# A change to a kernel

A Trainium2 kernel in Tile for eight cores. Each change is traced through the code before it is run; then its result is given, and at the end why.

## The inputs

From the reference program:

~~~python
kernel_name = 'mk_hybrid_d1_jaxref_r8_ab27fc'
~~~

The reference program's inputs, by name, type and shape, before any split over the cores:

~~~text
L0_attn_a_x: bfloat16 [8, 512, 128]
L0_attn_a_W_in: bfloat16 [128, 256]
L0_attn_a_b_in: bfloat16 [256]
L0_attn_a_W_gate: bfloat16 [128, 256]
L0_attn_a_b_gate: bfloat16 [256]
L0_attn_a_conv_w: bfloat16 [256, 1, 4]
L0_attn_a_conv_b: bfloat16 [256]
L0_attn_a_A_log: bfloat16 [256, 16]
L0_attn_a_D_skip: bfloat16 [256]
L0_attn_a_W_delta: bfloat16 [256, 256]
L0_attn_a_b_delta: bfloat16 [256]
L0_attn_a_W_B: bfloat16 [256, 16]
L0_attn_a_W_C: bfloat16 [256, 16]
L0_attn_a_W_out: bfloat16 [256, 128]
L0_attn_a_b_out: bfloat16 [128]
L0_attn_b_w_qkv: bfloat16 [128, 384]
L0_attn_b_b_qkv: bfloat16 [384]
L0_attn_b_w_out: bfloat16 [128, 128]
L0_attn_b_b_out: bfloat16 [128]
L0_ffn_wg: bfloat16 [8, 128]
L0_ffn_bg: bfloat16 [8]
L0_ffn_Wgate: bfloat16 [8, 512, 128]
L0_ffn_Wup: bfloat16 [8, 512, 128]
L0_ffn_Wdown: bfloat16 [8, 128, 512]
~~~

## The kernel

This version passes the check below. Lines that stand in the diff are not repeated here, as marked.

~~~python
from contextlib import ExitStack
import numpy as np
import ml_dtypes
from concourse import mybir
F32, BF, HF = mybir.dt.float32, mybir.dt.bfloat16, mybir.dt.float16
AF = mybir.ActivationFunctionType
OP = mybir.AluOpType
AX = mybir.AxisListType
NEG = -1e30
# ... lines 10 to 16 stand in the diff
    i = np.arange(256)[None, :] - 64
    inside = (np.abs(i - j) <= 64) & (j % 32 != 0)
    win = np.where(inside, 0.0, NEG)
    bd = np.kron(np.eye(8), np.ones((16, 1)))
    sel = np.kron(np.ones((4, 1)), np.kron(np.eye(4), np.ones((8, 1))))
    hsel = np.kron(np.eye(16), np.ones((8, 1)))
    onehot = np.zeros((128, 16, 128))
    onehot[np.arange(16), np.arange(16)] = 1
    sthot = np.zeros((128, 2, 128))
    for t in range(2):
        for hh in range(8):
            sthot[8 * t + hh, t, 16 * hh : 16 * hh + 16] = 1
    full = np.zeros((128, 4, 512))
    for b in range(4):
        qi = np.arange(128)[:, None] + 128 * b
        kj = np.arange(512)[None, :]
        full[:, b] = np.where((kj % 32 == 0) | (np.abs(qi - kj) <= 64), 0.0, NEG)
    near = [eye, bd, sel, hsel, win, np.where(inside, 1.0, 0.0)]
    far = [onehot.reshape(128, 2048), sthot.reshape(128, 256), full.reshape(128, 2048)]
    return [np.concatenate(t, axis=1).astype(ml_dtypes.bfloat16) for t in (near, far)]
def kernel(tc, ins, outs):
    nc = tc.nc
    I = {k[3:]: v for k, v in ins.items()}
    V, S, G, T, SY = nc.vector, nc.scalar, nc.gpsimd, nc.tensor, nc.sync
    near_np, far_np = _consts()
    near_d = nc.inline_tensor(near_np, name="near")
    far_d = nc.inline_tensor(far_np, name="far")
    with (
        tc.sbuf_pool(name="w", bufs=1) as wp,
        tc.sbuf_pool(name="t", bufs=2) as tp,
        tc.psum_pool(name="ps", bufs=2) as pp,
        tc.psum_pool(name="pw", bufs=3) as pq_,
    ):
        mstack = ExitStack()
        mp = mstack.enter_context(tc.sbuf_pool(name="m", bufs=1))
        tm = mstack.enter_context(tc.sbuf_pool(name="tm", bufs=2))
        def ps(shape=(128, 512), dt=F32):
            return pp.tile(list(shape), dt, name="ps", tag="ps")
        def pw(shape=(128, 2, 512), dt=F32):
            return pq_.tile(list(shape), dt, name="pw", tag="pw")
        def col(h):
            return slice(256 * h, 256 * h + 256)
        x0 = wp.tile([128, 4, 128], BF, name="x0")
        SY.dma_start(out=x0[:], in_=I["attn_a_x"][0, :, :].rearrange("(b p) d -> p b d", p=128))
        near = wp.tile([128, near_np.shape[1]], BF, name="near")
        S.dma_start(out=near[:], in_=near_d[:, :])
        cuts = ((0, 128), (128, 136), (136, 140), (140, 156), (156, 412), (412, 668))
        identb, bd, sel, hsel, win, win01 = (near[:, a:b] for a, b in cuts)
        w_in = wp.tile([128, 256], BF, name="w_in")
        SY.dma_start(out=w_in[:], in_=I["attn_a_W_in"][:, :])
        vrow = wp.tile([10, 128], BF, name="vrow")
# ... lines 68 to 74 stand in the diff
        SY.dma_start(out=w_delta[:], in_=I["attn_a_W_delta"][:, :].rearrange("(k p) n -> p k n", p=128))
        w_bc = wp.tile([128, 2, 32], BF, name="w_bc")
        G.dma_start(out=w_bc[:, :, 0:16], in_=I["attn_a_W_B"][:, :].rearrange("(k p) n -> p k n", p=128))
# ... lines 78 to 89 stand in the diff
        SY.dma_start(out=row[:, 384:392], in_=I["ffn_bg"][:].rearrange("(o d) -> o d", o=1))
        vrow2 = wp.tile([10, 128], BF, name="vrow2")
        SY.dma_start(out=vrow2[0:2, :], in_=I["attn_b_b_qkv"][0:256].rearrange("(k p) -> k p", p=128))
        SY.dma_start(out=vrow2[2:10, :], in_=I["ffn_wg"][:, :])
        ba_out, bb_out, bv_row, bg_row, zrow = row[:, 0:128], row[:, 128:256], row[:, 256:384], row[:, 384:392], row[:, 512:1024]
        w_out = wp.tile([128, 2, 128], BF, name="w_out")
        SY.dma_start(out=w_out[:], in_=I["attn_a_W_out"][:, :].rearrange("(k p) n -> p k n", p=128))
        w_qkv = wp.tile([128, 384], BF, name="w_qkv")
        SY.dma_start(out=w_qkv[:], in_=I["attn_b_w_qkv"][:, :])
        w_o = wp.tile([128, 128], BF, name="w_o")
# ... lines 100 to 131 stand in the diff
        sg = mp.tile([128, 2, 512], HF, name="sg")
        delta = mp.tile([128, 2, 512], F32, name="delta")
# ... lines 134 to 149 stand in the diff
        V.tensor_copy(vec[:], p[:])
        b_in, conv_b, b_gate, b_delta, d_skip = (vec[:, 2 * k : 2 * k + 2] for k in range(5))
        for h in range(2):
            transposed(xn0, xT, h)
        for h in range(2):
            c = col(h)
            pz = ps((128, 2, 256))
            for dt in range(2):
                T.matmul(pz[:, dt, :], w_in[:, 128 * dt : 128 * dt + 128], xT[:, c], start=True, stop=True)
# ... lines 159 to 181 stand in the diff
                    for k in range(2):
                        T.matmul(pb[:, b, :], act[:, k, 256 * h + 128 * b : 256 * h + 128 * b + 128], w_bc[:, k, 0:16], start=k == 0, stop=k == 1)
                V.tensor_copy(Btok[:, 2 * h : 2 * h + 2, :], pb[:])
                pu = ps((128, 4, 128), HF)
                for dt in range(2):
# ... lines 187 to 334 stand in the diff
        wgT = wp.tile([128, 8], BF, name="wgT")
# ... lines 336 to 353 stand in the diff
        onehot = far[0:16, 0:2048].rearrange("p (h k) -> p h k", h=16)
        sthot = far[0:16, 2048:2304].rearrange("p (t k) -> p t k", t=2)
        maskfull = far[:, 2304:].rearrange("p (b k) -> p b k", b=4)
        SY.dma_start(out=far[:], in_=far_d[:, :])
        kst = ap.tile([128, 16, 16], HF, name="kst")
        G.memset(kst[:], 0.0)
        vaug = ap.tile([128, 4, 16, 9], BF, name="vaug")
        G.memset(vaug[:, :, :, 8:9], 1.0)
        vst = ap.tile([128, 2, 8, 9], BF, name="vst")
        for t in range(2):
            G.tensor_copy(vst[:, t, :, 8:9], bd.unsqueeze(2))
        bdf = ap.tile([128, 8], F32, name="bdf")
        G.tensor_copy(bdf[:], bd)
        self_ = ap.tile([128, 4], F32, name="self_")
        G.tensor_copy(self_[:], sel)
        onesf16 = ap.tile([16, 1], F32, name="onesf16")
        G.memset(onesf16[:], 1.0)
        xnb = ap.tile([128, 4, 128], HF, name="xnb")
        aT = ap.tile([128, 512], HF, name="aT")
        q = ap.tile([128, 512], HF, name="q")
        kb = ap.tile([128, 512], HF, name="kb")
        kr = ap.tile([128, 4, 512], HF, name="kr")
# ... lines 376 to 414 stand in the diff
                T.matmul(pn[:, m, :], hsel, sq[:, m, :], start=True, stop=True)
            mx2 = ap.tile([16, 2], F32, name="mx2")
            V.reduce_max(mx2[:], pn[:], axis=AX.X)
            big = ap.tile([16, 1], F32, name="big")
            V.tensor_tensor(out=big[:], in0=mx2[:, 0:1], in1=mx2[:, 1:2], op=OP.mult)
            V.tensor_scalar(out=big[:], in0=big[:], scalar1=LIMIT * LIMIT, scalar2=None, op0=OP.is_le)
            pf = ps((1, 1))
            T.matmul(pf[:], big[:], onesf16[:], start=True, stop=True)
            flag = ap.tile([1, 1], mybir.dt.int32, name="flag")
            V.tensor_copy(flag[:], pf[:])
            return flag
        qlo = [max(0, 128 * c - 64) for c in range(4)]
        qhi = [min(512, 128 * c + 192) for c in range(4)]
        on = ap.tile([128, 4, 16, 8], HF, name="on")
        oT = ap.tile([128, 512], HF, name="oT")
        pst = ap.tile([128, 2, 512], BF, name="pst")
        pt_all = ap.tile([128, 4, 16, 256], BF, name="pt_all")
        x3 = wp.tile([128, 4, 128], F32, name="x3")
        xTb2 = wp.tile([128, 512], HF, name="xTb2")
        wr2 = wp.tile([128, 4, 8], HF, name="wr2")
        xn2 = wp.tile([128, 4, 128], HF, name="xn2")
        def strided_scores(shift):
            pss = pw()
            for t in range(2):
                T.matmul(pss[:, t, :], kst[:, 8 * t : 8 * t + 8, :].rearrange("p h k -> p (h k)"), q[:], start=True, stop=shift is None, skip_group_check=True)
                if shift is not None:
                    T.matmul(pss[:, t, :], sthot[:, t, :], shift[:], start=False, stop=True, skip_group_check=True)
            S.activation(pst[:], pss[:], AF.Exp)
        def scores(c, shift):
            n = qhi[c] - qlo[c]
            mo = qlo[c] - (128 * c - 64)
            for g in range(4):
                pe = pw((128, 4, 256))
                if shift is not None:
                    for hf in range(2):
                        T.matmul(
                            pe[:, 2 * hf : 2 * hf + 2, :n], identb, win[:, mo : mo + n].unsqueeze(1).to_broadcast([128, 2, n]),
                            start=True, stop=False, skip_group_check=True,
                        )
                for r in range(4):
                    T.matmul(
                        pe[:, r, :n], kr[32 * g : 32 * g + 32, r, 128 * c : 128 * c + 128], q[32 * g : 32 * g + 32, qlo[c] : qhi[c]],
                        start=shift is None, stop=shift is None, skip_group_check=True,
                    )
# ... lines 459 to 468 stand in the diff
                T.matmul(
                    pO[:, 8 * t : 8 * t + 8, :].rearrange("p h i -> p (h i)"), pst[:, t, 128 * b : 128 * b + 128],
                    vst[:, t, :, :].rearrange("p h i -> p (h i)"), start=t == 0, stop=False, skip_group_check=True,
                )
            for h in range(16):
                o = 128 * b - qlo[b]
                T.matmul(pO[:, h, :], pt_all[:, b, h, o : o + 128], vaug[:, b, h, :], start=False, stop=False, skip_group_check=True)
                if b > 0:
                    o = 128 * b - qlo[b - 1]
                    T.matmul(pO[0:64, h, :], pt_all[:, b - 1, h, o : o + 64], vaug[:, b - 1, h, :], start=False, stop=False, skip_group_check=True)
                if b < 3:
                    T.matmul(pO[64:128, h, :], pt_all[:, b + 1, h, 0:64], vaug[:, b + 1, h, :], start=False, stop=h == 15, skip_group_check=True)
            rc = tp.tile([128, 16, 1], F32, name="rc")
            V.reciprocal(rc[:], pO[:, :, 8:9])
            V.tensor_tensor(out=on[:, b, :, :], in0=pO[:, :, 0:8], in1=rc[:].to_broadcast([128, 16, 8]), op=OP.mult)
        def attn_post(h):
# ... lines 485 to 508 stand in the diff
                for g in range(4):
                    for r in range(4):
                        pm = ps()
                        T.matmul(pm[:], identb, maskfull[:, b, :], start=True, stop=False, skip_group_check=True)
                        T.matmul(
                            pm[:], q[32 * g : 32 * g + 32, 128 * b : 128 * b + 128], kr[32 * g : 32 * g + 32, r, :],
                            start=False, stop=True, skip_group_check=True,
                        )
                        V.reduce_max(mx[:, b, 4 * g + r : 4 * g + r + 1], pm[:], axis=AX.X)
            nm = ap.tile([128, 4, 16], BF, name="nm")
            V.tensor_scalar(out=nm[:], in0=mx[:], scalar1=-1.0, scalar2=None, op0=OP.mult)
            pt = ps((16, 4, 128), BF)
            for b in range(4):
                T.transpose(pt[:, b, :], nm[:, b, :], identb)
# ... lines 523 to 541 stand in the diff
            for h in range(2):
                cc.wait_inc(cc.sems[h], 16, acquire=[every[:, h, :, :]])
                for r in range(8):
                    (SY if r % 2 else S).dma_start(
# ... lines 546 to 548 stand in the diff
~~~

## The check

Each version is built for the chip and then run in the instruction-level simulator with its race detector on. The run must end, and the outputs must be finite and agree with the reference within bounds. A version can fail by a data race, a semaphore race, a deadlock, NaN or inf, wrong values, a read of memory that it has not written, or a refusal by the build. The simulator fills memory that was never written with NaN and refuses most reads of bytes that still belong to an earlier tile. Tile gives a tile its slot at its first write; tiles of one tag take their slots in the order in which the code first writes them, while other ready work may be reordered; a deadlock over slots is found when the kernel is built. The race detector takes semaphore waits and drains, with what follows from them, as order. Queue order serves between TensorE's matmuls and transposes, except in the row-tile case below; on another engine it does not order a compute instruction's write after an earlier compute instruction's read, whatever the distance. It also counts as data races, when nothing orders them, two engines on one PSUM bank and 32-partition quadrant, reads included; two matmuls from different row tiles of one tiling mode into one bank and quadrant; and two Pool instructions in which different Q7 cores both read or both write the same 16 partitions, the cores being counted from each operand's start partition. A wait on an engine's compute instruction covers its earlier compute instructions. Most reads of SBUF or PSUM bytes last written under another tensor's name are refused, padding included.

## Change 1, to the kernel above

~~~diff
--- before.py
+++ after.py
@@ -10,7 +10,8 @@
 SCALE = 8 ** -0.5
 LIMIT = 60.0
 def input_shard_spec():
-    return {"L0_attn_a_x": (("core_a", "core_b", "hbm"), None, None)}
+    every = (("core_a", "core_b", "hbm"), None, None)
+    return {k: every for k in ("L0_attn_a_x", "L0_ffn_Wgate", "L0_ffn_Wup", "L0_ffn_Wdown")}
 def _consts():
     eye = np.eye(128)
     j = np.arange(128)[:, None]
@@ -68,7 +69,7 @@
         for k, nm in enumerate(("b_in", "conv_b", "b_gate", "b_delta", "D_skip")):
             (SY, S)[k % 2].dma_start(out=vrow[2 * k : 2 * k + 2, :], in_=I["attn_a_" + nm][:].rearrange("(k p) -> k p", p=128))
         convw = wp.tile([128, 2, 4], BF, name="convw")
-        G.dma_start(out=convw[:], in_=I["attn_a_conv_w"][:, :, :].rearrange("(k p) o t -> p k (o t)", p=128))
+        S.dma_start(out=convw[:], in_=I["attn_a_conv_w"][:, :, :].rearrange("(k p) o t -> p k (o t)", p=128))
         w_gate = wp.tile([128, 256], BF, name="w_gate")
         SY.dma_start(out=w_gate[:], in_=I["attn_a_W_gate"][:, :])
         w_delta = wp.tile([128, 2, 256], BF, name="w_delta")
@@ -78,12 +79,12 @@
         alog = wp.tile([128, 2, 16], BF, name="alog")
         G.dma_start(out=alog[:], in_=I["attn_a_A_log"][:, :].rearrange("(k p) n -> p k n", p=128))
         G.dma_start(out=w_bc[:, :, 16:32], in_=I["attn_a_W_C"][:, :].rearrange("(k p) n -> p k n", p=128))
-        raw = mp.tile([128, 3, 8, 4, 128], BF, name="raw")
+        raw = mp.tile([128, 3, 4, 128], BF, name="raw")
         for m, nm in enumerate(("ffn_Wgate", "ffn_Wup")):
-            SY.dma_start(out=raw[:, m, :, :, :], in_=I[nm][:, :, :].rearrange("e (k p) d -> p e k d", p=128))
-        SY.dma_start(out=raw[:, 2, :, :, :].rearrange("p e k h -> p e (k h)"), in_=I["ffn_Wdown"][:, :, :].rearrange("e d h -> d e h"))
+            SY.dma_start(out=raw[:, m, :, :], in_=I[nm][0, :, :].rearrange("(k p) d -> p k d", p=128))
+        SY.dma_start(out=raw[:, 2, :, :].rearrange("p k h -> p (k h)"), in_=I["ffn_Wdown"][0, :, :])
         row = wp.tile([1, 1024], BF, name="row")
-        G.memset(row[:], 0.0)
+        V.memset(row[:], 0.0)
         SY.dma_start(out=row[:, 0:128], in_=I["attn_a_b_out"][:].rearrange("(o d) -> o d", o=1))
         SY.dma_start(out=row[:, 128:256], in_=I["attn_b_b_out"][:].rearrange("(o d) -> o d", o=1))
         SY.dma_start(out=row[:, 256:384], in_=I["attn_b_b_qkv"][256:384].rearrange("(o d) -> o d", o=1))
@@ -100,32 +101,46 @@
         SY.dma_start(out=w_o[:], in_=I["attn_b_w_out"][:, :])
         ones = wp.tile([1, 128], BF, name="ones")
         V.memset(ones[:], 1.0)
-        warm = wp.tile([1, 2], F32, name="warm")
-        V.memset(warm[:], 0.0)
-        S.activation(warm[:, 1:2], warm[:, 0:1], AF.Silu)
         neghalf = wp.tile([128, 4], F32, name="neghalf")
         G.memset(neghalf[:], -0.5)
         xz = mp.tile([128, 2, 516], HF, name="xz")
         G.memset(xz[:, :, 0:4], 0.0)
-        def layernorm(x, xn, h):
+        def ln_steps(x, xn, h):
             st = tp.tile([128, 2, 6], F32, name="st")
             mv = tp.tile([128, 2, 2], F32, name="mv")
             rs = tp.tile([128, 2], F32, name="rs")
             for b in range(2):
                 V.bn_stats(st[:, b, :], x[:, 2 * h + b, :])
+            for b in range(2):
                 V.bn_aggr(mv[:, b, :], st[:, b, :])
             V.tensor_scalar(out=rs[:], in0=mv[:, :, 1], scalar1=1e-5, scalar2=None, op0=OP.add)
             G.tensor_tensor(out=rs[:], in0=rs[:], in1=neghalf[:, 0:2], op=OP.pow)
+            yield
             for b in range(2):
                 V.tensor_scalar(
                     out=xn[:, 2 * h + b, :], in0=x[:, 2 * h + b, :], scalar1=mv[:, b, 0:1], scalar2=rs[:, b : b + 1],
                     op0=OP.subtract, op1=OP.mult,
                 )
+            yield
+        def layernorm(x, xn, h):
+            for _ in ln_steps(x, xn, h):
+                pass
+        def turn_steps(xn, o, h):
+            pt = ps((128, 2, 128), HF)
+            for b in range(2):
+                T.transpose(pt[:, b, :], xn[:, 2 * h + b, :], identh[:])
+            yield
+            S.copy(o[:, col(h)], pt[:].rearrange("p b t -> p (b t)"))
+            yield
         def transposed(xn, o, h):
-            pt = ps((128, 2, 128), HF)
-            for b in range(2):
-                T.transpose(pt[:, b, :], xn[:, 2 * h + b, :], identh[:])
-            S.copy(o[:, col(h)], pt[:].rearrange("p b t -> p (b t)"))
+            for _ in turn_steps(xn, o, h):
+                pass
+        def steps(*gens):
+            for g in gens:
+                yield from g
+        def finish(g):
+            for _ in g:
+                pass
         xn0 = mp.tile([128, 4, 128], HF, name="xn0")
         xT = mp.tile([128, 512], HF, name="xT")
         act = mp.tile([128, 2, 512], HF, name="act")
@@ -134,16 +149,24 @@
         u = mp.tile([128, 2, 512], HF, name="u")
         uT = mp.tile([128, 2, 4, 128], HF, name="uT")
         Btok = mp.tile([128, 4, 16], HF, name="Btok")
+        warm = wp.tile([1, 2], F32, name="warm")
+        V.memset(warm[:], 0.0)
+        S.activation(warm[:, 1:2], warm[:, 0:1], AF.Exp)
+        negA = mp.tile([128, 2, 16], F32, name="negA")
+        load = S.activation(negA[:], alog[:], AF.Exp)
+        with tc.issue_after(load.ins):
+            S.activation(warm[:, 1:2], warm[:, 0:1], AF.Silu)
         identh = wp.tile([128, 128], HF, name="identh")
         V.tensor_copy(identh[:], identb)
         layernorm(x0, xn0, 0)
+        layernorm(x0, xn0, 1)
         convf = mp.tile([128, 2, 4], F32, name="convf")
         V.tensor_copy(convf[:], convw[:])
+        V.tensor_scalar(out=negA[:], in0=negA[:], scalar1=-1.0, scalar2=None, op0=OP.mult)
         dgw = mp.tile([128, 2, 5, 128], BF, name="dgw")
         for dt in range(2):
             for k in range(4):
-                V.tensor_scalar(out=dgw[:, dt, k, :], in0=identb, scalar1=convf[:, dt, k : k + 1], scalar2=None, op0=OP.mult)
-        layernorm(x0, xn0, 1)
+                G.tensor_scalar(out=dgw[:, dt, k, :], in0=identb, scalar1=convf[:, dt, k : k + 1], scalar2=None, op0=OP.mult)
         p = ps((128, 10), BF)
         T.transpose(p[:], vrow[:], identb[:10, :10])
         vec = wp.tile([128, 10], F32, name="vec")
@@ -159,23 +182,19 @@
             xc = slice(4 + 256 * h, 260 + 256 * h)
             V.tensor_scalar(out=xz[:, 0, xc], in0=pz[:, 0, :], scalar1=b_in[:, 0:1], scalar2=None, op0=OP.add)
             S.activation(xz[:, 1, xc], pz[:, 1, :], AF.Identity, bias=b_in[:, 1:2])
-            pg = pw()
-            for dt in range(2):
-                T.matmul(pg[:, dt, 0:256], w_gate[:, 128 * dt : 128 * dt + 128], xT[:, c], start=True, stop=True)
-            pc = pw()
+            pc = [pw((128, 256)), pw((128, 256))]
             for dt in range(2):
                 for k in range(4):
-                    T.matmul(pc[:, dt, 0:256], dgw[:, dt, k, :], xz[:, dt, 1 + k + 256 * h : 257 + k + 256 * h], start=k == 0, stop=k == 3)
-                S.activation(sg[:, dt, c], pg[:, dt, 0:256], AF.Silu, bias=b_gate[:, dt : dt + 1])
-                last_silu = S.activation(act[:, dt, c], pc[:, dt, 0:256], AF.Silu, bias=conv_b[:, dt : dt + 1])
+                    T.matmul(pc[dt][:], dgw[:, dt, k, :], xz[:, dt, 1 + k + 256 * h : 257 + k + 256 * h], start=k == 0, stop=k == 3)
+                last_silu = S.activation(act[:, dt, c], pc[dt][:], AF.Silu, bias=conv_b[:, dt : dt + 1])
         with tc.issue_after(last_silu.ins):
             for h in range(2):
                 c = col(h)
-                pd = pw()
+                pd = [pw((128, 256)), ps((128, 256))]
                 for dt in range(2):
                     for k in range(2):
-                        T.matmul(pd[:, dt, 0:256], w_delta[:, k, 128 * dt : 128 * dt + 128], act[:, k, c], start=k == 0, stop=k == 1)
-                    last_soft = S.activation(delta[:, dt, c], pd[:, dt, 0:256], AF.Softplus, bias=b_delta[:, dt : dt + 1])
+                        T.matmul(pd[dt][:], w_delta[:, k, 128 * dt : 128 * dt + 128], act[:, k, c], start=k == 0, stop=k == 1)
+                    last_soft = S.activation(delta[:, dt, c], pd[dt][:], AF.Softplus, bias=b_delta[:, dt : dt + 1])
                     V.tensor_tensor(out=u[:, dt, c], in0=delta[:, dt, c], in1=act[:, dt, c], op=OP.mult)
                 pb = ps((128, 2, 16))
                 for b in range(2):
@@ -187,148 +206,35 @@
                     for b in range(2):
                         T.transpose(pu[:, 2 * dt + b, :], u[:, dt, 256 * h + 128 * b : 256 * h + 128 * b + 128], identh[:])
                 V.tensor_copy(uT[:, :, 2 * h : 2 * h + 2, :], pu[:].rearrange("p (a b) t -> p a b t", a=2))
-        negA = mp.tile([128, 2, 16], F32, name="negA")
+        xg = mp.tile([128, 2, 512], HF, name="xg")
         with tc.issue_after(last_soft.ins):
-            S.activation(negA[:], alog[:], AF.Exp)
-        V.tensor_scalar(out=negA[:], in0=negA[:], scalar1=-1.0, scalar2=None, op0=OP.mult)
+            for dt in range(2):
+                pg = pw((128, 512))
+                T.matmul(pg[:], w_gate[:, 128 * dt : 128 * dt + 128], xT[:], start=True, stop=True)
+                S.activation(xg[:, dt, :], pg[:], AF.Identity, bias=b_gate[:, dt : dt + 1])
         for dt in range(2):
             V.tensor_scalar(out=dgw[:, dt, 4, :], in0=identb, scalar1=d_skip[:, dt : dt + 1], scalar2=None, op0=OP.mult)
-        wts = wp.tile([128, 3, 8, 4, 128], BF, name="wts")
-        wgt, wut, wdt = (wts[:, m, :, :, :] for m in range(3))
-        def turn_weights(g):
-            m, e = g // 8, g % 8
+        wts = wp.tile([128, 8, 3, 4, 128], BF, name="wts")
+        wgt, wut, wdt = (wts[:, :, m, :, :] for m in range(3))
+        mine = mp.tile([128, 3, 4, 128], BF, name="mine")
+        for m in range(3):
             pt = ps((128, 4, 128), BF)
             for k in range(4):
-                T.transpose(pt[:, k, :], raw[:, m, e, k, :], identb)
-            S.copy(wts[:, m, e, :, :].rearrange("p k d -> p (k d)"), pt[:].rearrange("p k d -> p (k d)"))
-        dAs = [mp.tile([128, 2, 256], F32, name=f"dA{k}") for k in range(4)]
+                T.transpose(pt[:, k, :], raw[:, m, k, :], identb)
+            V.tensor_copy(mine[:, m, :, :], pt[:])
+        with tc.collective(replica_groups=[list(range(8))], shared_outs=[wts[:]], sems=1) as cc:
+            cc.remote_dma_broadcast_einops(
+                wts[:].rearrange("p e m k d -> p e (m k d)"), mine[:].rearrange("p m k d -> p (m k d)"),
+                remote_sem=cc.sems[0], repeat="R p f -> S p R f",
+            )
+            cc.wait_inc(cc.sems[0], 16, acquire=[wts[:]])
+        dAs = [mp.tile([128, 2, 512], F32, name=f"dA{k}") for k in range(4)]
         for d in dAs:
             G.memset(d[:, :, 0:1], 0.0)
-        carry = mp.tile([128, 2, 16], F32, name="carry")
         x1 = wp.tile([128, 4, 128], F32, name="x1")
         def bias_rows(po, brow):
             n = po.shape[1] * po.shape[2]
             T.matmul(po[:].rearrange("p b d -> p (b d)"), ones[:], brow, start=True, stop=False, skip_group_check=True)
-        def scan(hf):
-            c = col(hf)
-            yacc = pw((128, 2, 256))
-            for dt in range(2):
-                T.matmul(yacc[:, dt, :], dgw[:, dt, 4, :], act[:, dt, c], start=dt == 0, stop=False, skip_group_check=True)
-            for n in range(16):
-                dgB = tm.tile([128, 2, 128], HF, name="dgB", bufs=4)
-                G.tensor_tensor(
-                    out=dgB[:],
-                    in0=identb.unsqueeze(1).to_broadcast([128, 2, 128]),
-                    in1=Btok[:, 2 * hf : 2 * hf + 2, n : n + 1].to_broadcast([128, 2, 128]),
-                    op=OP.mult,
-                )
-                if hf == 0:
-                    dA = dAs[n % 4]
-                else:
-                    dA = tm.tile([128, 2, 256], F32, name="dAt", bufs=4)
-                o = 1 - hf
-                for dt in range(2):
-                    last = S.activation(dA[:, dt, o:], delta[:, dt, 256 * hf + o : 256 * hf + 256], AF.Exp, scale=negA[:, dt, n : n + 1])
-                pB = pw((128, 2, 256))
-                for dt in range(2):
-                    for b in range(2):
-                        T.matmul(pB[:, dt, 128 * b : 128 * b + 128], uT[:, dt, 2 * hf + b, :], dgB[:, b, :], start=True, stop=True)
-                h = tm.tile([128, 2, 256], HF, name="h", bufs=4)
-                if hf == 0:
-                    V.tensor_tensor_scan(
-                        h[:].rearrange("p a t -> p (a t)"), dA[:].rearrange("p a t -> p (a t)"), pB[:].rearrange("p a t -> p (a t)"),
-                        0.0, OP.mult, OP.add,
-                    )
-                    V.tensor_copy(carry[:, :, n : n + 1], h[:, :, 255:256])
-                else:
-                    for dt in range(2):
-                        V.tensor_tensor_scan(h[:, dt, :], dA[:, dt, :], pB[:, dt, :], carry[:, dt, n : n + 1], OP.mult, OP.add)
-                pC = ps((128, 256))
-                for k in range(2):
-                    T.matmul(pC[:], w_bc[:, k, 16 + n : 17 + n].to_broadcast([128, 128]), act[:, k, c], start=k == 0, stop=k == 1)
-                cbn = tm.tile([128, 256], HF, name="cbn", bufs=4)
-                S.copy(cbn[:], pC[:])
-                hc = tm.tile([128, 2, 256], HF, name="hc", bufs=4)
-                for dt, eng in ((0, V), (1, G)):
-                    eng.tensor_tensor(out=hc[:, dt, :], in0=h[:, dt, :], in1=cbn[:], op=OP.mult)
-                T.matmul(
-                    yacc[:].rearrange("p a t -> p (a t)"), identh[:], hc[:].rearrange("p a t -> p (a t)"),
-                    start=False, stop=n == 15, skip_group_check=True,
-                )
-                if hf == 0:
-                    turn_weights(n)
-                elif n < 8:
-                    turn_weights(16 + n)
-            return yacc, last
-        def scan_out(hf, yacc):
-            c = col(hf)
-            gated = tm.tile([128, 2, 256], HF, name="gated")
-            V.tensor_tensor(out=gated[:], in0=yacc[:], in1=sg[:, :, c], op=OP.mult)
-            po = ps((128, 2, 128))
-            bias_rows(po, ba_out.unsqueeze(1).to_broadcast([1, 2, 128]))
-            for b in range(2):
-                for k in range(2):
-                    T.matmul(po[:, b, :], gated[:, k, 128 * b : 128 * b + 128], w_out[:, k, :], start=False, stop=k == 1, skip_group_check=True)
-            V.tensor_tensor(out=x1[:, 2 * hf : 2 * hf + 2, :], in0=po[:], in1=x0[:, 2 * hf : 2 * hf + 2, :], op=OP.add)
-        def ffn_pre(x, h, xTb, wr, xn):
-            layernorm(x, xn, h)
-            transposed(xn, xTb, h)
-            pl = ps((128, 2, 8))
-            for b in range(2):
-                T.matmul(pl[:, b, :], xTb[:, 256 * h + 128 * b : 256 * h + 128 * b + 128], wgT[:], start=b == 0, stop=False, skip_group_check=True)
-                T.matmul(pl[:, b, :], ones[:], bg_row, start=False, stop=True, skip_group_check=True)
-            lg = tp.tile([128, 2, 8], F32, name="lg")
-            V.tensor_copy(lg[:], pl[:])
-            m8 = tp.tile([128, 2, 8], F32, name="m8")
-            for b in range(2):
-                V.max(m8[:, b, :], lg[:, b, :])
-            dm = tp.tile([128, 2, 1], F32, name="dm")
-            V.tensor_tensor(out=dm[:], in0=m8[:, :, 0:1], in1=m8[:, :, 1:2], op=OP.subtract)
-            th = tp.tile([128, 2, 1], F32, name="th")
-            S.activation(th[:], dm[:], AF.Tanh, scale=0.5)
-            ga = tp.tile([128, 2, 8], F32, name="ga")
-            gb = tp.tile([128, 2, 8], F32, name="gb")
-            for b in range(2):
-                V.tensor_scalar(out=ga[:, b, :], in0=lg[:, b, :], scalar1=m8[:, b, 1:2], scalar2=0.5, op0=OP.is_ge, op1=OP.mult)
-                V.scalar_tensor_tensor(out=gb[:, b, :], in0=lg[:, b, :], scalar=m8[:, b, 0:1], in1=ga[:, b, :], op0=OP.is_ge, op1=OP.subtract)
-            for b in range(2):
-                V.scalar_tensor_tensor(
-                    out=wr[:, 2 * h + b, :], in0=gb[:, b, :], scalar=th[:, b, :], in1=ga[:, b, :], op0=OP.mult, op1=OP.add
-                )
-        def ffn_body(x, xo, h, xTb, wr):
-            c = col(h)
-            pa = ps((128, 2, 128))
-            bias_rows(pa, zrow[:, 0:256])
-            for e in range(8):
-                pwe = ps((128, 256))
-                for b in range(2):
-                    T.matmul(pwe[:, 128 * b : 128 * b + 128], wr[:, 2 * h + b, e : e + 1].to_broadcast([128, 128]), identh[:], start=True, stop=True)
-                xe = tp.tile([128, 256], HF, name="xe", bufs=4)
-                if e < 2:
-                    V.tensor_tensor(out=xe[:], in0=pwe[:], in1=xTb[:, c], op=OP.mult)
-                else:
-                    wbe = tp.tile([128, 256], HF, name="wbe", bufs=3)
-                    S.copy(wbe[:], pwe[:])
-                    G.tensor_tensor(out=xe[:], in0=wbe[:], in1=xTb[:, c], op=OP.mult)
-                pg = pw((128, 4, 256))
-                for k in range(4):
-                    T.matmul(pg[:, k, :], wgt[:, e, k, :], xTb[:, c], start=True, stop=True)
-                pu = pw((128, 4, 256))
-                for k in range(4):
-                    T.matmul(pu[:, k, :], wut[:, e, k, :], xe[:], start=True, stop=True)
-                sl = tp.tile([128, 4, 256], HF, name="sl", bufs=3)
-                last = S.activation(sl[:], pg[:], AF.Silu)
-                hh = tp.tile([128, 4, 256], HF, name="hh", bufs=3)
-                V.tensor_tensor(out=hh[:], in0=pu[:], in1=sl[:], op=OP.mult)
-                for k in range(4):
-                    for b in range(2):
-                        T.matmul(
-                            pa[:, b, :], hh[:, k, 128 * b : 128 * b + 128], wdt[:, e, k, :],
-                            start=False, stop=(e == 7 and k == 3), skip_group_check=True,
-                        )
-            V.tensor_tensor(out=xo, in0=pa[:], in1=x[:, 2 * h : 2 * h + 2, :], op=OP.add)
-            return last
-        yacc, _ = scan(0)
         p = ps((128, 10), BF)
         T.transpose(p[:], vrow2[:], identb[:10, :10])
         vec2 = wp.tile([128, 2], F32, name="vec2")
@@ -336,18 +242,164 @@
         V.tensor_copy(vec2[:], p[:, 0:2])
         V.tensor_copy(wgT[:], p[:, 2:10])
         bq, bk = vec2[:, 0:1], vec2[:, 1:2]
+        manual = ExitStack()
+        EN = mybir.EngineType
+        manual.enter_context(tc.manual_schedule(engines={EN.PE, EN.Activation, EN.DVE, EN.Pool}))
+        yacc = pw()
+        for dt in range(2):
+            T.matmul(yacc[:, dt, :], dgw[:, dt, 4, :], act[:, dt, :], start=True, stop=False)
+        dgBs, pBs, hcs = {}, {}, {}
+        def prep(n):
+            dgBs[n] = tm.tile([128, 4, 128], HF, name="dgB", bufs=3)
+            G.tensor_tensor(
+                out=dgBs[n][:], in0=identb.unsqueeze(1).to_broadcast([128, 4, 128]),
+                in1=Btok[:, :, n : n + 1].to_broadcast([128, 4, 128]), op=OP.mult,
+            )
+        def inputs(n):
+            for dt in range(2):
+                S.activation(dAs[n % 4][:, dt, 1:512], delta[:, dt, 1:512], AF.Exp, scale=negA[:, dt, n : n + 1])
+            pBs[n] = pw()
+            for dt in range(2):
+                for b in range(4):
+                    T.matmul(pBs[n][:, dt, 128 * b : 128 * b + 128], uT[:, dt, b, :], dgBs[n][:, b, :], start=True, stop=True)
+        def gather(n):
+            for dt in range(2):
+                T.matmul(yacc[:, dt, :], identh[:], hcs[n][:, dt, :], start=False, stop=n == 15)
+        prep(0)
+        prep(1)
+        inputs(0)
+        for n in range(16):
+            if n + 2 < 16:
+                prep(n + 2)
+            if n + 1 < 16:
+                inputs(n + 1)
+            pC = ps()
+            for k in range(2):
+                T.matmul(pC[:], w_bc[:, k, 16 + n : 17 + n].to_broadcast([128, 128]), act[:, k, :], start=k == 0, stop=k == 1)
+            cbn = tm.tile([128, 512], HF, name="cbn", bufs=3)
+            S.copy(cbn[:], pC[:])
+            h = tm.tile([128, 2, 512], HF, name="h", bufs=3)
+            V.tensor_tensor_scan(
+                h[:].rearrange("p a t -> p (a t)"), dAs[n % 4][:].rearrange("p a t -> p (a t)"), pBs[n][:].rearrange("p a t -> p (a t)"),
+                0.0, OP.mult, OP.add,
+            )
+            hcs[n] = tm.tile([128, 2, 512], HF, name="hc", bufs=3)
+            for dt, eng in ((0, V), (1, G if n < 15 else V)):
+                eng.tensor_tensor(out=hcs[n][:, dt, :], in0=h[:, dt, :], in1=cbn[:], op=OP.mult)
+            if n > 0:
+                gather(n - 1)
+        for dt in range(2):
+            S.activation(sg[:, dt, :], xg[:, dt, :], AF.Silu)
+        gather(15)
+        def scan_out(h):
+            c = col(h)
+            gated = tm.tile([128, 2, 256], HF, name="gated")
+            V.tensor_tensor(out=gated[:], in0=yacc[:, :, c], in1=sg[:, :, c], op=OP.mult)
+            yield
+            po = ps((128, 2, 128))
+            bias_rows(po, ba_out.unsqueeze(1).to_broadcast([1, 2, 128]))
+            for b in range(2):
+                for k in range(2):
+                    T.matmul(po[:, b, :], gated[:, k, 128 * b : 128 * b + 128], w_out[:, k, :], start=False, stop=k == 1, skip_group_check=True)
+            yield
+            V.tensor_tensor(out=x1[:, 2 * h : 2 * h + 2, :], in0=po[:], in1=x0[:, 2 * h : 2 * h + 2, :], op=OP.add)
+        def ffn_pre(x, h, xTb, wr, xn):
+            yield from ln_steps(x, xn, h)
+            yield from turn_steps(xn, xTb, h)
+            pl = ps((128, 2, 8))
+            for b in range(2):
+                T.matmul(pl[:, b, :], xTb[:, 256 * h + 128 * b : 256 * h + 128 * b + 128], wgT[:], start=b == 0, stop=False, skip_group_check=True)
+                T.matmul(pl[:, b, :], ones[:], bg_row, start=False, stop=True, skip_group_check=True)
+            yield
+            lg = tp.tile([128, 2, 8], F32, name="lg")
+            V.tensor_copy(lg[:], pl[:])
+            m8 = tp.tile([128, 2, 8], F32, name="m8")
+            for b in range(2):
+                V.max(m8[:, b, :], lg[:, b, :])
+            dm = tp.tile([128, 2, 1], F32, name="dm")
+            V.tensor_tensor(out=dm[:], in0=m8[:, :, 0:1], in1=m8[:, :, 1:2], op=OP.subtract)
+            th = tp.tile([128, 2, 1], F32, name="th")
+            ga = tp.tile([128, 2, 8], F32, name="ga")
+            gb = tp.tile([128, 2, 8], F32, name="gb")
+            for b in range(2):
+                V.tensor_scalar(out=ga[:, b, :], in0=lg[:, b, :], scalar1=m8[:, b, 1:2], scalar2=0.5, op0=OP.is_ge, op1=OP.mult)
+                if b == 0:
+                    S.activation(th[:], dm[:], AF.Tanh, scale=0.5)
+                V.scalar_tensor_tensor(out=gb[:, b, :], in0=lg[:, b, :], scalar=m8[:, b, 0:1], in1=ga[:, b, :], op0=OP.is_ge, op1=OP.subtract)
+            yield
+            for b in range(2):
+                V.scalar_tensor_tensor(
+                    out=wr[:, 2 * h + b, :], in0=gb[:, b, :], scalar=th[:, b, :], in1=ga[:, b, :], op0=OP.mult, op1=OP.add
+                )
+            yield
+        def ffn_body(x, xo, h, xTb, wr, first=(), side=()):
+            c = col(h)
+            first, side = iter(first), iter(side)
+            pa = None
+            xes, pgs, sls, hhs = {}, {}, {}, {}
+            def weigh(e):
+                pwe = ps((128, 256))
+                for b in range(2):
+                    T.matmul(pwe[:, 128 * b : 128 * b + 128], wr[:, 2 * h + b, e : e + 1].to_broadcast([128, 128]), identh[:], start=True, stop=True)
+                xes[e] = tp.tile([128, 256], HF, name="xe", bufs=4)
+                if e < 2:
+                    V.tensor_tensor(out=xes[e][:], in0=pwe[:], in1=xTb[:, c], op=OP.mult)
+                else:
+                    wbe = tp.tile([128, 256], HF, name="wbe", bufs=3)
+                    S.copy(wbe[:], pwe[:])
+                    G.tensor_tensor(out=xes[e][:], in0=wbe[:], in1=xTb[:, c], op=OP.mult)
+            def gate(e):
+                pg = pw((128, 4, 256))
+                for k in range(4):
+                    T.matmul(pg[:, k, :], wgt[:, e, k, :], xTb[:, c], start=True, stop=True)
+                sls[e] = tp.tile([128, 4, 256], HF, name="sl", bufs=3)
+                S.activation(sls[e][:], pg[:], AF.Silu)
+            def up(e):
+                pu = pw((128, 4, 256))
+                for k in range(4):
+                    T.matmul(pu[:, k, :], wut[:, e, k, :], xes[e][:], start=True, stop=True)
+                hhs[e] = tp.tile([128, 4, 256], HF, name="hh", bufs=3)
+                V.tensor_tensor(out=hhs[e][:], in0=pu[:], in1=sls[e][:], op=OP.mult)
+            def down(e):
+                for k in range(4):
+                    for b in range(2):
+                        T.matmul(
+                            pa[:, b, :], hhs[e][:, k, 128 * b : 128 * b + 128], wdt[:, e, k, :],
+                            start=False, stop=(e == 7 and k == 3), skip_group_check=True,
+                        )
+            gate(0)
+            next(first, None)
+            gate(1)
+            finish(first)
+            weigh(0)
+            weigh(1)
+            for e in range(8):
+                if 0 < e < 7:
+                    gate(e + 1)
+                up(e)
+                if e == 0:
+                    pa = ps((128, 2, 128))
+                    bias_rows(pa, zrow[:, 0:256])
+                if e + 2 < 8:
+                    weigh(e + 2)
+                next(side, None)
+                if e > 0:
+                    down(e - 1)
+                next(side, None)
+            down(7)
+            finish(side)
+            V.tensor_tensor(out=xo, in0=pa[:], in1=x[:, 2 * h : 2 * h + 2, :], op=OP.add)
         xTb1 = wp.tile([128, 512], HF, name="xTb1")
         wr1 = wp.tile([128, 4, 8], HF, name="wr1")
         xn1 = wp.tile([128, 4, 128], HF, name="xn1")
         x2 = wp.tile([128, 4, 128], F32, name="x2")
-        scan_out(0, yacc)
-        ffn_pre(x1, 0, xTb1, wr1, xn1)
-        yacc, last_exp = scan(1)
-        scan_out(1, yacc)
-        ffn_pre(x1, 1, xTb1, wr1, xn1)
-        with tc.issue_after(last_exp.ins):
-            ffn_body(x1, x2[:, 0:2, :], 0, xTb1, wr1)
-        mstack.close()
+        c0, c1 = (steps(scan_out(h), ffn_pre(x1, h, xTb1, wr1, xn1)) for h in range(2))
+        next(c0)
+        next(c1)
+        for _ in range(5):
+            next(c0)
+            next(c1) if _ > 1 else None
+        ffn_body(x1, x2[:, 0:2, :], 0, xTb1, wr1, first=c0, side=c1)
         astack = ExitStack()
         ap = astack.enter_context(tc.sbuf_pool(name="a", bufs=1))
         far = ap.tile([128, far_np.shape[1]], BF, name="far")
@@ -376,39 +428,40 @@
         sq = ap.tile([128, 2, 512], BF, name="sq")
         def attn_pre(h):
             c = col(h)
-            layernorm(x2, xnb, h)
-            transposed(xnb, aT, h)
+            yield from ln_steps(x2, xnb, h)
+            yield from turn_steps(xnb, aT, h)
             pqk = ps((128, 2, 256))
-            for m in range(2):
+            for m in (1, 0):
                 T.matmul(pqk[:, m, :], w_qkv[:, 128 * m : 128 * m + 128], aT[:, c], start=True, stop=True)
+            yield
             S.activation(kb[:, c], pqk[:, 1, :], AF.Identity, bias=bk)
             V.tensor_scalar(out=q[:, c], in0=pqk[:, 0, :], scalar1=bq, scalar2=SCALE, op0=OP.add, op1=OP.mult)
+            pv = ps((128, 2, 128))
+            bias_rows(pv, bv_row.unsqueeze(1).to_broadcast([1, 2, 128]))
+            for b in range(2):
+                T.matmul(pv[:, b, :], aT[:, 256 * h + 128 * b : 256 * h + 128 * b + 128], w_qkv[:, 256:384], start=False, stop=True, skip_group_check=True)
+            yield
             for r in range(4):
                 (G if h == 0 else V).tensor_scalar(out=kr[:, r, c], in0=kb[:, c], scalar1=self_[:, r : r + 1], scalar2=None, op0=OP.mult)
+            V.tensor_copy(vaug[:, 2 * h : 2 * h + 2, :, 0:8], pv[:].rearrange("p c (h i) -> p c h i", i=8))
             for g in range(4):
                 G.tensor_copy(kst[32 * g : 32 * g + 32, 4 * g : 4 * g + 4, 8 * h : 8 * h + 8], kr[32 * g : 32 * g + 32, :, 256 * h : 256 * h + 256 : 32])
-            pv = ps((128, 2, 128))
-            bias_rows(pv, bv_row.unsqueeze(1).to_broadcast([1, 2, 128]))
-            for b in range(2):
-                T.matmul(pv[:, b, :], aT[:, 256 * h + 128 * b : 256 * h + 128 * b + 128], w_qkv[:, 256:384], start=False, stop=True, skip_group_check=True)
-            V.tensor_copy(vaug[:, 2 * h : 2 * h + 2, :, 0:8], pv[:].rearrange("p c (h i) -> p c h i", i=8))
             G.tensor_tensor(out=sq[:, 0, c], in0=q[:, c], in1=q[:, c], op=OP.mult)
             G.tensor_tensor(out=sq[:, 1, c], in0=kb[:, c], in1=kb[:, c], op=OP.mult)
-        attn_pre(0)
-        last_silu = ffn_body(x1, x2[:, 2:4, :], 1, xTb1, wr1)
-        attn_pre(1)
-        pvs = ps((128, 128))
-        T.matmul(pvs[:], ones[:], bv_row, start=True, stop=False)
-        aTst = ap.tile([128, 8, 16], HF, name="aTst")
-        V.tensor_copy(aTst[:], aT[:, 0:512:32].unsqueeze(1).to_broadcast([128, 8, 16]))
-        T.matmul(pvs[:], aTst[:].rearrange("p a b -> p (a b)"), w_qkv[:, 256:384], start=False, stop=True)
-        for t in range(2):
-            V.tensor_tensor(
-                out=vst[:, t, :, 0:8],
-                in0=pvs[:, 64 * t : 64 * t + 64].rearrange("p (h i) -> p h i", i=8),
-                in1=bdf[:].unsqueeze(2).to_broadcast([128, 8, 8]),
-                op=OP.mult,
-            )
+            yield
+        def strided_values():
+            pvs = ps((128, 128))
+            T.matmul(pvs[:], ones[:], bv_row, start=True, stop=False)
+            aTst = ap.tile([128, 8, 16], HF, name="aTst")
+            V.tensor_copy(aTst[:], aT[:, 0:512:32].unsqueeze(1).to_broadcast([128, 8, 16]))
+            T.matmul(pvs[:], aTst[:].rearrange("p a b -> p (a b)"), w_qkv[:, 256:384], start=False, stop=True)
+            for t in range(2):
+                V.tensor_tensor(
+                    out=vst[:, t, :, 0:8],
+                    in0=pvs[:, 64 * t : 64 * t + 64].rearrange("p (h i) -> p h i", i=8),
+                    in1=bdf[:].unsqueeze(2).to_broadcast([128, 8, 8]),
+                    op=OP.mult,
+                )
         def largest():
             pn = pw((16, 2, 512))
             for m in range(2):
@@ -459,10 +512,10 @@
                     if shift is not None:
                         T.matmul(pe[:, r, :n], onehot[:, 4 * g + r, :], shift[:, qlo[c] : qhi[c]], start=False, stop=True, skip_group_check=True)
                 pt = pt_all[:, c, 4 * g : 4 * g + 4, :n]
-                last = S.activation(pt, pe[:, :, :n], AF.Exp)
+                S.activation(pt, pe[:, :, :n], AF.Exp)
                 if shift is None:
                     V.tensor_tensor(out=pt, in0=pt, in1=win01[:, mo : mo + n].unsqueeze(1).to_broadcast([128, 4, n]), op=OP.mult)
-            return last
+                yield
         def values(b):
             pO = ps((128, 16, 9))
             for t in range(2):
@@ -485,24 +538,38 @@
             pt = ps((128, 2, 128), HF)
             for b in range(2):
                 T.transpose(pt[:, b, :], on[:, 2 * h + b, :, :].rearrange("p h i -> p (h i)"), identh[:])
+            yield
             V.tensor_copy(oT[:, col(h)], pt[:].rearrange("p b t -> p (b t)"))
+            yield
             po = ps((128, 2, 128))
             bias_rows(po, bb_out.unsqueeze(1).to_broadcast([1, 2, 128]))
             for b in range(2):
                 T.matmul(po[:, b, :], oT[:, 256 * h + 128 * b : 256 * h + 128 * b + 128], w_o[:], start=False, stop=True, skip_group_check=True)
+            yield
             V.tensor_tensor(out=x3[:, 2 * h : 2 * h + 2, :], in0=po[:], in1=x2[:, 2 * h : 2 * h + 2, :], op=OP.add)
-            ffn_pre(x3, h, xTb2, wr2, xn2)
-        def attend(shift):
-            scores(0, shift)
+            yield from ffn_pre(x3, h, xTb2, wr2, xn2)
+        def attend(shift, before=()):
+            before = iter(before)
+            for _ in scores(0, shift):
+                next(before, None)
+                next(before, None)
+            finish(before)
+            if shift is None:
+                strided_values()
             strided_scores(shift)
-            scores(1, shift)
+            finish(scores(1, shift))
             values(0)
-            scores(2, shift)
+            finish(scores(2, shift))
             values(1)
-            attn_post(0)
-            scores(3, shift)
+            post = attn_post(0)
+            for _ in scores(3, shift):
+                next(post, None)
+                next(post, None)
             values(2)
+            next(post, None)
+            next(post, None)
             values(3)
+            finish(post)
         def true_max():
             mx = ap.tile([128, 4, 16], F32, name="mx")
             for b in range(4):
@@ -523,19 +590,18 @@
             shift = ap.tile([16, 512], BF, name="shift")
             V.tensor_copy(shift[:], pt[:].rearrange("p b t -> p (b t)"))
             return shift
-        with tc.issue_after(last_silu.ins):
-            attend(None)
-            flag = largest()
+        ffn_body(x1, x2[:, 2:4, :], 1, xTb1, wr1, side=attn_pre(0))
+        attend(None, before=attn_pre(1))
+        flag = largest()
         safe_heads = nc.values_load(flag[0:1, 0:1], min_val=0, max_val=16)
         with tc.If(safe_heads < 16):
             attend(true_max())
-        attn_post(1)
-        astack.close()
+        post = attn_post(1)
         every = wp.tile([128, 2, 8, 256], BF, name="every")
         x4 = wp.tile([128, 4, 128], BF, name="x4")
         with tc.collective(replica_groups=[list(range(8))], shared_outs=[every[:]], sems=2) as cc:
             for h in range(2):
-                ffn_body(x3, x4[:, 2 * h : 2 * h + 2, :], h, xTb2, wr2)
+                ffn_body(x3, x4[:, 2 * h : 2 * h + 2, :], h, xTb2, wr2, side=post if h == 0 else ())
                 cc.remote_dma_broadcast_einops(
                     every[:, h, :, :], x4[:, 2 * h : 2 * h + 2, :].rearrange("p b d -> p (b d)"), remote_sem=cc.sems[h], repeat="R p f -> S p R f"
                 )
@@ -546,3 +612,6 @@
                         out=outs[0][r, 256 * h : 256 * h + 256, :].rearrange("(b p) d -> p b d", p=128),
                         in_=every[:, h, r, :].rearrange("p (b d) -> p b d", b=2),
                     )
+        manual.close()
+        astack.close()
+        mstack.close()
~~~

### Trace

1. The diff, hunk by hunk.
 - Input spec: `ffn_Wgate`, `ffn_Wup` and `ffn_Wdown` are now sharded over cores.
 - `convw` DMA moves to the S queue. `raw` shrinks to `[128, 3, 4, 128]`. `row` memset moves to V.
 - `layernorm` and `transposed` become generators (`ln_steps`, `turn_steps`) with `yield`s. `steps` and `finish` drive them.
 - `warm` and `negA` move early. `dgw` moves to Pool. `pc` and `pd` become 1 KiB tiles of tags `pw` and `ps`. `xg` holds the gate.
 - `mine` and `wts` arrive through a collective with one semaphore.
 - `tc.manual_schedule` over PE, Activation, DVE and Pool runs from the scan to the end.
 - The scan covers all 512 tokens: `yacc` is one `pw` tile, with `dgB`, `h`, `hc` and `cbn` at `bufs=3`.
 - `ffn_body` is pipelined and takes `first` and `side` generators. `attn_pre`, `scores` and `attn_post` yield.
 - The m, tm and a pools now stay open together and close at the end.

2. Weights. `raw[:, m, :, :]` takes expert 0 of the shard, and `raw[:, 2]` takes `[d, (k h)]`. Each of the 12 blocks is transposed into `mine`, [128, 3, 4, 128]. The broadcast pattern `S p R f` puts rank R's 1536 elements at `wts[:, R]`, and `wgt, wut, wdt` index `[:, e, m]`. Is `wts` read too early? `cc.wait_inc(cc.sems[0], 16, acquire=[wts[:]])` precedes every reader, so this closes.

3. Space, since three pools now overlap.
 - w: about 54 KiB (`wts` 24576 bytes, `every` 8192).
 - m: about 44 KiB (`dAs` 4 × 4096 = 16384).
 - tm: 3072 + 3072 + 6144 + 6144 + 2048 bytes, 20 KiB.
 - tp: about 17 KiB.
 - a: about 58 KiB (`pt_all` 32768, `far` 8704).
 The sum is about 193 KiB, against the roughly 208 KiB usable per partition that the Trainium skill's SBUF page gives. The margin is wide enough.

4. PSUM. Tag `ps` has 2 slots of one bank. Tag `pw` has 3 slots of two banks ([128, 2, 512] F32 is 4 KiB). That is 2 + 6 = 8 banks, the whole memory. So every `ps` tile competes for exactly two slots.

5. The scan.
 - `yacc` holds one `pw` slot, and its two halves are separate banks, each opened by its own `start=True`.
 - n=0: `inputs(0)` ran before; `prep(2)`, `inputs(1)`, pC, scan 0. pB(0) and pB(1) fill the other two slots.
 - n=1: pB(2) waits for pB(0), whose reader is V's scan 0, issued earlier.
 - n=14: pB(15) waits for scan 13. n=15: no new pB.
 - `dgB` of n+2 takes the slot of n-1, whose matmuls were issued in `inputs(n-1)`.
 - Is the state reset between the two dt halves? Column 0 of each `dAs` half is set to 0.0 and `S.activation` writes only 1:512, so it is. No cycle.

6. First FFN, with `c0` and `c1`. The yields of `scan_out` + `ffn_pre` are: 1 gated, 2 po, 3 x1 add and stats, 4 xn, 5 transposes, 6 S.copy, 7 pl, 8 lg, 9 wr.
 - After the five trips c0 has reached 6 and c1 has reached 4. `gate(0)` reads `xTb1[:, 0:256]`, which c0's step 6 wrote.
 - In `ffn_body`, `pa` takes one `ps` slot at e=0 and keeps it until the last add, so one slot is left.
 - c1 in e=0 after `weigh(2)`: step 5 (pt), then step 6 (S.copy). e=1: `weigh(3)`, step 7 (pl), `down(0)`, step 8 (lg). At every `weigh` the single remaining slot has its reader already issued. This closes.

7. FFN of half 1 with `side=attn_pre(0)`. Yields: 1 stats, 2 xn, 3 pt, 4 copy, 5 pqk, 6 kb/q and pv, 7 kr/vaug.
 - Two steps per e: e=0 does 1, 2; e=1 does 3, 4; e=2 does 5, 6. So `pv` is live when e=3 reaches `weigh(5)`.
 - Does that cycle? `pwe` of e=5 waits for `pv`, read by `V.tensor_copy(vaug...)` in step 7. V's queue before that copy holds only `hh` of e=3, whose matmuls precede `weigh(5)` on PE. `weigh(5)` uses S and G, not V. V proceeds and frees the slot, so the wait ends.

8. `attend`. In `scores` only `pw` is used, so `attn_pre(1)` has both `ps` slots. At its step 6 pqk and pv are both live, which is exactly two. In `scores(3)`, 8 steps of `attn_post(0)` end with pl live; `values(2)` takes the other slot and its readers are on V, followed by lg. `strided_values` comes after `finish(before)`, so `aT` is complete. These close.

9. Last FFN, half 0: `side=post` with `post = attn_post(1)`. Count its yields:
 - 1: pt transposes of `on`.
 - 2: V copy to `oT`.
 - 3: po matmuls.
 - 4: x3 add and layernorm stats (no yield between them).
 - 5: xn.
 - 6: `turn_steps` transposes into `pt`, a `ps` tile.
 - 7: `S.copy(o[:, col(h)], ...)`.
 - 8: pl. 9: lg. 10: wr.
 The parity differs from step 7 of this trace: here e=0 does 1, 2; e=1 does 3, 4; e=2 does 5, 6. So `pt` is written by PE at the end of e=2, and its only reader is issued in e=3.

10. Trip e=3 by hand. The code order is `gate(4)`, `up(3)`, `weigh(5)`, then `next(side, None)`, which is step 7.
 - `weigh(5)` does `pwe = ps((128, 256))`. Slot A holds `pa`, which `down(2)` to `down(7)` still write. Slot B holds `pt`. PE's first matmul into `pwe` must wait until `pt` is released.
 - `pt` is released by `S.copy(o[:, col(h)], pt[:]...)`.
 - For e=5 the `else` branch runs: `S.copy(wbe[:], pwe[:])`. It is issued on Activation before the step 7 copy, and it needs the matmuls of `weigh(5)`.

11. Can Activation take the `pt` copy first? Outside a manual block, other ready work could be reordered. Here `manual.enter_context(tc.manual_schedule(engines={EN.PE, EN.Activation, EN.DVE, EN.Pool}))` is open until `manual.close()` at the very end, so PE and Activation keep the order written. The Trainium skill also calls ScalarE's queue strict FIFO. The cycle is: PE `weigh(5)` → slot B → S copy of `pt` → S copy of `wbe` (in front in the queue) → PE `weigh(5)`.

12. Does anything break it?
 - A third `ps` slot: no, `tc.psum_pool(name="ps", bufs=2)`.
 - An early end of `pa`: no, `V.tensor_tensor(out=xo, in0=pa[:], ...)` comes after `down(7)`.
 - A different split of the steps: `first=()` consumes nothing from `post`, and both `next(side, None)` calls run at e=0 too.
 The difference from step 7 is the reader's engine: V there, S here. The cycle depends on no data or timing.

13. Weighing. Weights, space, the scan, the first two FFN passes and `attend` close. The fault at e=3 of the last FFN's first half holds on any schedule that keeps the written order on PE and Activation. Since slots are assigned while the kernel is built, it should be met there, before any value is computed. The remaining doubt is how strictly the manual block binds Activation; its definition is not among the printed lines. The forecast is a deadlock over `ps` slots.

Verdict before the run: it deadlocks (chance of passing: 9 in 100).

### Result

The version deadlocked.

~~~text
concourse.bass_interp.DeadlockException: Deadlock detected!
Tile ps_2629 (needed by I-2630, InstMatmult from kernel.py::343) is waiting for a slot of tag 'ps' (without tag= or offset=, a tile's tag is its name) of pool 'ps' (bufs=2); all of that tag's slots are held by ps_2525, ps_2612.
If the tiles on a line above must be live at the same time, raise bufs= for their tag or give some of them another tag.
Core 0, ins I-2631, InstMatmult from kernel.py::343 deadlocked waiting for instruction I-2630, InstMatmult from kernel.py::343 to start in instruction I-2631
Core 0, ins I-2634, InstTensorCopy from kernel.py::349 deadlocked waiting for instruction I-2631, InstMatmult from kernel.py::343 to complete in instruction I-2634
Core 0, ins I-2634, InstTensorCopy from kernel.py::349 deadlocked waiting for instruction I-2630, InstMatmult from kernel.py::343 to complete in instruction I-2634
Core 0, ins I-2635, InstTensorTensor from kernel.py::350 deadlocked waiting for instruction I-2634, InstTensorCopy from kernel.py::349 to complete in instruction I-2635
Core 0, ins I-2636, InstTensorCopy from kernel.py::133 deadlocked waiting for instruction I-2634, InstTensorCopy from kernel.py::349 to start in instruction I-2636
Core 0, ins I-2637, InstMatmult from kernel.py::366 deadlocked waiting for instruction I-2631, InstMatmult from kernel.py::343 to start in instruction I-2637
Core 0, ins I-2638, InstMatmult from kernel.py::366 deadlocked waiting for instruction I-2637, InstMatmult from kernel.py::366 to start in instruction I-2638
Core 0, ins I-2639, InstMatmult from kernel.py::366 deadlocked waiting for instruction I-2637, InstMatmult from kernel.py::366 to start in instruction I-2639
Core 0, ins I-2640, InstMatmult from kernel.py::366 deadlocked waiting for instruction I-2639, Inst
~~~

## Trying a fix

Steps 9 to 12 found it: `ps_2629` is `pwe`; `ps_2525` and `ps_2612` are `pa` and `pt`; core 0's I-2634 and I-2636 are the `wbe` and `pt` copies. The message is cut. Repair: issue `pt`'s reader before `weigh(5)` by advancing `post` once; moving shared yields would expose `pqk`.

~~~diff
--- before.py
+++ after.py
@@ -598,4 +598,5 @@
             attend(true_max())
         post = attn_post(1)
+        next(post)
         every = wp.tile([128, 2, 8, 256], BF, name="every")
         x4 = wp.tile([128, 4, 128], BF, name="x4")
~~~

The layernorm transposes and their Activation copy now both fall in e=2, before `weigh(5)`; pl and lg both fall in e=3. The new crossings are the first `pt` before `weigh(2)` and `po` before `weigh(3)`. Vector reads both, behind only `hh` of e=0 and e=1, whose matmuls come earlier on PE, so neither closes a cycle. No space is added. A later fault hidden by the deadlock is the main risk. Chance of passing: 82 in 100.

The patched version passed the check.

The run confirms that advancing `post` once clears the deadlock; the patched version was not run on a chip. It cures the fault and gives up the overlap of `post`'s first transposes with trip e=0. Two wordings of the try are false. The list of new crossings leaves some out: the first `pt` also stays unread across `weigh(0)`, `weigh(1)` and `pa`. These can use the other slot, whose readers on Vector stand ahead of the `oT` copy, so they close no cycle. Nor is Vector "behind only `hh` of e=0 and e=1". The multiplications into `xes[0]` and `xes[1]`, and for `po` the `oT` copy, also stand ahead; none closes a cycle.

## Why change 1 failed

The deciding rule comes from the message: a tile waits for a slot of its tag until a held one is released. Under a fixed engine order, the read that releases it must not stand behind an instruction that needs the new tile. Before the change, `transposed` issued the transposes and their copy together, and no `yield` let a `weigh` in between.

On a chip. The build stops while the instructions are being ordered, so no program exists and nothing reaches a chip.

The trace in hindsight. The forecast was right, by the true cause. Steps 9 to 11 decided it.

Four wordings are false:
- Step 1: "`dgw` moves to Pool". Only indices 0 to 3 move; index 4 stays on V.
- Step 1: "`warm` and `negA` move early". Only `negA` moves earlier; `warm` moves later, from after `ones` to after `Btok`.
- Step 1: "`mine` and `wts` arrive through a collective". Only `wts` arrives; `mine` is the local source that each core sends.
- Step 9: "The parity differs from step 7 of this trace: here e=0 does 1, 2". The pairing is identical there. What differs is that the transposes come third there and sixth here.

Step 11 assumed that the manual block binds Activation's order, and step 13 left that as the remaining doubt, because its definition is not printed. The message settles it: the `pt` copy waits for the `wbe` copy "to start". The patched version issues step 1 of `post` before the loop and steps 3, 5, 7 and 9 one trip earlier, while the even steps keep their trips. It passes, which agrees with this. The counts in steps 4, 6, 7, 8 and 10 hold on recount.

To carry over. When a kernel is split into generators interleaved under a fixed engine order, check at every `yield` which PSUM tiles are still unread. Then check whether code run before the next step needs a slot of the same tag that only the release of such a tile can give, and whether the reader, through queue order or data, waits for an instruction that needs the new tile.
